# A change to a kernel

A Trainium2 kernel in Tile for eight cores. Each change is traced through the code before it is run; then its result is given, and at the end why.

## The inputs

From the reference program:

~~~python
kernel_name = 'mk_adj_resnorm_d2_adj_64_36567a'
def setup_float32(seed: int = 0):
    np.random.seed(seed)
    _w = jnp.asarray
    def _rec_inputs():
        import jax
        import jax.numpy as jnp
        _gk = jax.random.key(0)
        x = -0.0002928 + 1 * jax.random.normal(jax.random.fold_in(_gk, 1), (8, 2048, 64), jnp.float32)
        _w = (1.0 + jnp.arange(2048, dtype=jnp.float32)) ** -0.5
        _w = _w / _w.mean()
        _pij = jnp.clip(0.00390625 * _w[:, None] * _w[None, :], 0.0, 1.0)
        _a = jax.random.uniform(jax.random.fold_in(_gk, 2), (2048, 2048)) < _pij
        _a = jnp.logical_or(_a, jnp.swapaxes(_a, -1, -2))
        _a = jnp.logical_or(_a, jnp.eye(2048, dtype=bool))
        _af = _a.astype(jnp.float32)
        _af = _af / jnp.maximum(_af.sum(-1, keepdims=True), 1.0)
        adj = _af
        return x, adj
    x, adj = _rec_inputs()
    def _L0_gnn_setup():
        import jax, jax.numpy as jnp
        import numpy as np
        key = jax.random.key(0)
        ks = jax.random.split(key, 5)
        B, N, IN, OUT, K, D = (32, 2048, 64, 64, 3, 16)
        x = jax.random.normal(ks[0], (B, N, IN), dtype=jnp.float32)
        A = jax.random.uniform(ks[1], (N, N), dtype=jnp.float32)
        A = A / jnp.sum(A, axis=-1, keepdims=True)
        embedding = jax.random.normal(ks[2], (N, D), dtype=jnp.float32) * 0.3
        weight = jax.random.normal(ks[3], (D, K, IN, OUT), dtype=jnp.float32) * 0.1
        bias = jax.random.normal(ks[4], (D, OUT), dtype=jnp.float32) * 0.1
        return {'x': x, 'A': A, 'embedding': embedding, 'weight': weight, 'bias': bias}
    _L0_gnn_all = _L0_gnn_setup()
    _L0_gnn_in = {k: v for k, v in _L0_gnn_all.items() if k in ('embedding', 'weight', 'bias', )}
    del _L0_gnn_all
    def _L1_gnn_setup():
        import jax, jax.numpy as jnp
        import numpy as np
        CHEB_K = 3
        EMBED_DIM = 16
        DIM_IN = 64
        DIM_OUT = 64
        key = jax.random.key(0)
        k1, k2, k3, k4, k5 = jax.random.split(key, 5)
        B, N, C, D = (32, 2048, DIM_IN, EMBED_DIM)
        x = jax.random.normal(k1, (B, N, C), dtype=jnp.float32)
        node_embeddings = jax.random.normal(k2, (N, D), dtype=jnp.float32)
        lap = jax.random.normal(k3, (N, N), dtype=jnp.float32) / jnp.sqrt(jnp.float32(N))
        weights_pool = jax.random.normal(k4, (D, CHEB_K + 1, C, DIM_OUT), dtype=jnp.float32) * 0.05
        bias_pool = jax.random.normal(k5, (D, DIM_OUT), dtype=jnp.float32) * 0.05
        return {'x': x, 'node_embeddings': node_embeddings, 'lap': lap, 'weights_pool': weights_pool, 'bias_pool': bias_pool}
    _L1_gnn_all = _L1_gnn_setup()
    _L1_gnn_in = {k: v for k, v in _L1_gnn_all.items() if k in ('node_embeddings', 'weights_pool', 'bias_pool', )}
    del _L1_gnn_all
    return {
        "x": x,
        "adj": adj,
        "L0_gnn_embedding": _L0_gnn_in["embedding"],
        "L0_gnn_weight": _L0_gnn_in["weight"],
        "L0_gnn_bias": _L0_gnn_in["bias"],
        "L1_gnn_node_embeddings": _L1_gnn_in["node_embeddings"],
        "L1_gnn_weights_pool": _L1_gnn_in["weights_pool"],
        "L1_gnn_bias_pool": _L1_gnn_in["bias_pool"],
    }
def setup_inputs():
    return {k: jnp.asarray(v).astype(jnp.bfloat16) for k, v in setup_float32(0).items()}
~~~

## The kernel

This version passes the check below. Lines that stand in the diff are not repeated here, as marked.

~~~python
from concourse import mybir
import concourse.bass as bass
from concourse.masks import make_identity
BF = mybir.dt.bfloat16
F32 = mybir.dt.float32
ALU = mybir.AluOpType
AF = mybir.ActivationFunctionType
AX = mybir.AxisListType
GROUPS = [list(range(8))]
def input_shard_spec():
    return {}
class Kern:
    def __init__(self, tc, ins, outs, sb, ps):
        self.tc, self.nc, self.ins, self.out, self.sb, self.ps = tc, tc.nc, ins, outs[0], sb, ps
        self.flip = 0
    def evac(self, out, in_, scale=None, eng=None):
        nc = self.nc
        if eng is None:
            self.flip = (self.flip + 1) % 9
            eng = "s" if self.flip % 2 == 0 or self.flip == 1 else "v"
        if eng == "s":
            if scale is None:
                nc.scalar.copy(out, in_)
            else:
                nc.scalar.activation(out=out, in_=in_, func=AF.Copy, scale=scale)
        else:
            if scale is None:
                nc.vector.tensor_copy(out, in_)
            else:
                nc.vector.tensor_scalar(out=out, in0=in_, scalar1=scale, scalar2=None, op0=ALU.mult)
    def mm_bank(self):
        return self.ps.tile([128, 512], F32, name="mmb", tag="mm", bufs=4)
    def mm_bank_bf(self):
        return self.ps.tile([128, 1024], BF, name="mmt", tag="mm", bufs=4)
    def big_bank(self):
        return self.ps.tile([128, 512], F32, name="bigb", tag="big", bufs=4)
    def load(self):
        nc, sb, ins = self.nc, self.sb, self.ins
        pid = nc.sync.partition_id()
        own = bass.ds(pid * 2, 2)
        t = lambda shape, name, dt=BF: sb.tile(shape, dt, name=name)
        self.e_all = t([128, 16, 16], "e_all")
        self.e_own = [t([128, 2, 16], "e_own0"), t([128, 2, 16], "e_own1")]
        self.bias = [t([16, 64], "bias0"), t([16, 64], "bias1")]
# ... lines 45 to 91 stand in the diff
        nc.gpsimd.memset(self.XB[0][64:128, :, 0], 0.0)
        self.WA = [sb.tile([128, 128, 2, 64], BF, name="WA0", tag="WA"), None]
        self.WB = [t([128, 64, 2, 64], "WB0"), t([128, 128, 2, 64], "WB1")]
        self.AT = t([128, 16, 2, 128], "AT")
# ... lines 96 to 132 stand in the diff
                nc.tensor.transpose(
                    p[:, 128 * i : 128 * i + 128],
# ... lines 135 to 218 stand in the diff
        r = 64 + 32 * g
        ev = self.eT[0][r : r + 16].rearrange("p q (a j) -> p j q a", j=2)
        for k in range(4):
# ... lines 222 to 255 stand in the diff
            self.resid = [self.sb.tile([128, 128, 8], BF, name=f"resid{i}") for i in range(2)]
        for h in range(2):
            p = self.mm_bank_bf()
            for b in range(4):
                nc.tensor.transpose(p[:, 128 * b : 128 * b + 128], src(4 * h + b), self.ident[:])
            pv = p[:, 0:512].rearrange("p (b j) -> p b j", b=4)
            for q in range(2):
                self.evac(
                    self.XA[l][0:64, :, q, 4 * h : 4 * h + 4].rearrange("c j b -> c b j"),
                    pv[64 * q : 64 * q + 64], eng="s",
                )
            nc.vector.tensor_tensor(
                out=self.resid[l][:, :, 4 * h : 4 * h + 4].rearrange("p j b -> p b j"),
                in0=pv,
                in1=self.bT[l][:].unsqueeze(1).to_broadcast([128, 4, 128]),
                op=ALU.add,
            )
    def evac_T(self, dst, r0, h, pv, scale=None):
        for b2 in range(2):
            self.evac(
                dst[r0 : r0 + 64].rearrange("c j q (h k b) -> c h b k q j", h=2, k=2)[:, h, b2],
                pv[64 * b2 : 64 * b2 + 64], scale=scale, eng="sv"[b2],
            )
    def evac_T0(self, h, pv, scale):
        for jp in range(2):
            for b2 in range(2):
                self.evac(
                    self.XB[0][64 * jp : 64 * jp + 64, :, jp].rearrange("c a q (h k b) -> c h b k q a", h=2, k=2)[:, h, b2],
                    pv[64 * b2 : 64 * b2 + 64].rearrange("p k q (a j) -> p j k q a", j=2)[:, jp],
                    scale=scale, eng="sv"[b2],
                )
# ... lines 287 to 303 stand in the diff
            for k in range(2):
# ... lines 305 to 323 stand in the diff
            pv = p[:].rearrange("p (k q j) -> p k q j", k=2, q=2)
            for k in range(2):
                for t in range(16):
                    c0 = 256 * (t % 2) + 128 * k
                    nc.tensor.matmul(
# ... lines 329 to 336 stand in the diff
        for k in range(4):
            b = self.big_bank()
            nc.tensor.matmul(
                b[:], lhsT=self.ident[:],
                rhs=self.resid[l][:, 32 * k : 32 * k + 32].unsqueeze(2).to_broadcast([128, 32, 2, 8]),
                start=True, stop=False,
            )
            for j in range(32):
                J = 32 * k + j
                nc.tensor.matmul(
                    b[:, 16 * j : 16 * j + 16],
                    lhsT=self.WA[l][:, J].rearrange("p q o -> p (q o)"),
                    rhs=self.XA[l][:, J].rearrange("p q b -> p (q b)"),
                    start=False, stop=False,
                )
            y.append(b)
        hop()
        yT = sb.tile([128, 8, 128], BF, name=f"yT{l}", tag="yT")
        for k in range(4):
            b = y[k]
            n = 16 if l == 0 else 32
            w = 512 // n
            for j in range(n):
                J = n * k + j
                nc.tensor.matmul(
                    b[:, w * j : w * j + w],
                    lhsT=self.WB[l][:, J].rearrange("p q o -> p (q o)"),
                    rhs=self.XB[l][:, J].rearrange("p j q b -> p (j q b)" if l == 0 else "p q b -> p (q b)"),
                    start=False, stop=j == n - 1,
                )
            bv = b[:].rearrange("p (j q b) -> p q b j", q=2, b=8)
# ... lines 368 to 451 stand in the diff
~~~

## The check

Each version is built for the chip and then run in the instruction-level simulator with its race detector on. The run must end, and the outputs must be finite and agree with the reference within bounds. A version can fail by a data race, a semaphore race, a deadlock, NaN or inf, wrong values, a read of memory that it has not written, or a refusal by the build. The simulator fills memory that was never written with NaN and refuses most reads of bytes that still belong to an earlier tile. Tile gives a tile its slot at its first write; tiles of one tag take their slots in the order in which the code first writes them, while other ready work may be reordered; a deadlock over slots is found when the kernel is built.

## Change 1, to the kernel above

~~~diff
--- before.py
+++ after.py
@@ -45,47 +45,53 @@
         self.a_sb = sb.tile([128, 2, 2048], BF, name="a_sb", tag="apt")
         self.x_all = sb.tile([128, 8192], BF, name="x_all", tag="xall")
         self.xo = sb.tile([128, 8, 2, 64], BF, name="xo", tag="xo")
-        self.wraw = [sb.tile([128, 128, 64], BF, name="wraw0", tag="wr"), t([128, 128, 64], "wraw1")]
+        self.wr = t([128, 128, 64], "wr")
+        self.wrB = sb.tile([128, 128, 64], BF, name="wrB", tag="wrB")
         e0, e1 = ins["L0_gnn_embedding"], ins["L1_gnn_node_embeddings"]
-        for l in range(2):
-            nc.vector.memset(self.wraw[l][0:64, 64:128, :], 0.0)
-        nc.scalar.dma_start(out=self.e_all[:], in_=e1.rearrange("(j t) d -> j t d", t=16))
-        nc.sync.dma_start(out=self.e_own[0][:], in_=e0.rearrange("(j t) d -> j t d", t=16)[:, own, :])
-        nc.sync.dma_start(out=self.e_own[1][:], in_=e1.rearrange("(j t) d -> j t d", t=16)[:, own, :])
-        nc.sync.dma_start(out=self.a_sb[:], in_=ins["adj"].rearrange("(j t) m -> j t m", t=16)[:, own, :])
-        W0 = ins["L0_gnn_weight"]
-        W1 = ins["L1_gnn_weights_pool"]
-        for l, W in ((0, W0), (1, W1)):
-            f = W.rearrange("d k i o -> d (k i) o")
-            kb = 64 if l == 0 else 128
-            for g in range(2):
-                nc.scalar.dma_start(out=self.wraw[l][32 * g : 32 * g + 16], in_=f[:, 0:128, :])
-                nc.scalar.dma_start(out=self.wraw[l][32 * g + 16 : 32 * g + 32, 0:64], in_=f[:, 128:192, :])
-                nc.scalar.dma_start(out=self.wraw[l][64 + 32 * g : 80 + 32 * g, 0:kb], in_=f[:, 128 : 128 + kb, :])
-            if l == 0:
-                xv = self.x_all[:].rearrange("p (b f) -> p b f", b=8)
-                for h in range(2):
-                    nc.sync.dma_start(
-                        out=xv[:, 4 * h : 4 * h + 4],
-                        in_=ins["x"][4 * h : 4 * h + 4].rearrange("b (j t) c -> j b (t c)", t=16),
-                    )
-                nc.sync.dma_start(
-                    out=self.xo[:], in_=ins["x"].rearrange("b (j t) c -> j b t c", t=16)[:, :, own, :]
-                )
-                nc.scalar.dma_start(out=self.bias[0][:], in_=ins["L0_gnn_bias"][:, :])
-                nc.scalar.dma_start(out=self.bias[1][:], in_=ins["L1_gnn_bias_pool"][:, :])
-    def consts(self):
-        nc, sb = self.nc, self.sb
         self.ident = sb.tile([128, 128], BF, name="ident")
         make_identity(nc, self.ident[:])
-        self.cmat = sb.tile([128, 128], BF, name="cmat")
+        nc.gpsimd.memset(self.wr[:, 64:128, :], 0.0)
+        W0 = ins["L0_gnn_weight"].rearrange("d k i o -> d (k i) o")
+        W1 = ins["L1_gnn_weights_pool"].rearrange("d k i o -> d (k i) o")
+        xv = self.x_all[:].rearrange("p (b f) -> p b f", b=8)
+        nc.scalar.dma_start(out=self.e_all[:], in_=e1.rearrange("(j t) d -> j t d", t=16))
+        for l, n in ((0, "L0_gnn_bias"), (1, "L1_gnn_bias_pool")):
+            nc.scalar.dma_start(out=self.bias[l][:], in_=ins[n][:, :])
+        nc.sync.dma_start(out=self.e_own[1][:], in_=e1.rearrange("(j t) d -> j t d", t=16)[:, own, :])
+        nc.sync.dma_start(out=self.e_own[0][:], in_=e0.rearrange("(j t) d -> j t d", t=16)[:, own, :])
+        nc.sync.dma_start(out=self.a_sb[:], in_=ins["adj"].rearrange("(j t) m -> j t m", t=16)[:, own, :])
+        def x_half(h):
+            nc.sync.dma_start(
+                out=xv[:, 4 * h : 4 * h + 4],
+                in_=ins["x"][4 * h : 4 * h + 4].rearrange("b (j t) c -> j b (t c)", t=16),
+            )
+        x_half(0)
+        for g in range(2):
+            nc.sync.dma_start(out=self.wr[32 * g : 32 * g + 16], in_=W0[:, 0:128, :])
+            nc.sync.dma_start(out=self.wr[32 * g + 16 : 32 * g + 32, 0:64], in_=W0[:, 128:192, :])
+        x_half(1)
+        for g in range(2):
+            nc.sync.dma_start(out=self.wr[64 + 32 * g : 80 + 32 * g, 0:64], in_=W0[:, 128:192, :])
+        nc.sync.dma_start(
+            out=self.xo[:], in_=ins["x"].rearrange("b (j t) c -> j b t c", t=16)[:, :, own, :]
+        )
+        for g in range(4):
+            nc.sync.dma_start(out=self.wrB[32 * g : 32 * g + 16], in_=W1[:, 128:256, :])
+        self.W1 = W1
+    def load_W1A(self):
+        for g in range(4):
+            self.nc.sync.dma_start(out=self.wr[32 * g : 32 * g + 16], in_=self.W1[:, 0:128, :])
+            self.nc.sync.dma_start(out=self.wr[32 * g + 16 : 32 * g + 32, 0:64], in_=self.W1[:, 128:192, :])
+    def consts(self):
+        nc, sb = self.nc, self.sb
+        t = lambda shape, name, dt=BF: sb.tile(shape, dt, name=name)
+        self.cmat = t([128, 128], "cmat")
         nc.gpsimd.memset(self.cmat[:], 0.0)
         for q in range(2):
             nc.gpsimd.memset(self.cmat[64 * q : 64 * q + 64, 64 * q : 64 * q + 64], -1.0 / 64)
         nc.gpsimd.tensor_tensor(out=self.cmat[:], in0=self.cmat[:], in1=self.ident[:], op=ALU.add)
-        self.eps = sb.tile([128, 1], F32, name="eps")
+        self.eps = t([128, 1], "eps", F32)
         nc.vector.memset(self.eps[:], 1e-5)
-        t = lambda shape, name, dt=BF: sb.tile(shape, dt, name=name)
         self.XA = [sb.tile([128, 128, 2, 8], BF, name="XA0", tag="XA"), None]
         self.XB = [sb.tile([128, 64, 2, 2, 8], BF, name="XB0", tag="XB"), None]
         nc.gpsimd.memset(self.XB[0][0:64, :, 1], 0.0)
@@ -96,37 +102,32 @@
         self.eT = [t([128, 2, 128], "eT0"), t([128, 2, 128], "eT1")]
         self.eT_all = t([128, 2048], "eT_all")
         self.bT = [t([128, 128], "bT0"), t([128, 128], "bT1")]
-    def embed(self):
-        nc, sb = self.nc, self.sb
-        for l in range(2):
-            rep = sb.tile([128, 2, 4, 32], BF, name=f"erep{l}")
-            src = self.e_own[l][:].unsqueeze(2).to_broadcast([128, 2, 4, 16])
-            nc.vector.tensor_copy(rep[:, :, :, 0:16], src)
-            nc.vector.tensor_scalar(
-                out=rep[:, :, :, 16:32], in0=src, scalar1=-1.0, scalar2=None, op0=ALU.mult
-            )
-            p = self.mm_bank_bf()
-            for q in range(2):
-                nc.tensor.transpose(
-                    p[:, 128 * q : 128 * q + 128], rep[:, q].rearrange("p g d -> p (g d)"), self.ident[:]
-                )
-            self.evac(self.eT[l][:].rearrange("p q j -> p (q j)"), p[:, 0:256], eng="v")
-            p = self.mm_bank()
-            for q in range(2):
-                nc.tensor.matmul(
-                    p[64 * q : 64 * q + 64, 0:128],
-                    lhsT=self.bias[l][:],
-                    rhs=self.eT[l][0:16, q, :],
-                    start=True,
-                    stop=True,
-                    tile_position=(0, 64 * q),
-                )
-            self.evac(self.bT[l][:], p[:, 0:128], eng="v")
-        rep = sb.tile([128, 16, 4, 32], BF, name="erepall", tag="t1all")
-        nc.gpsimd.memset(rep[:], 0.0)
-        nc.vector.tensor_copy(
-            rep[:, :, :, 0:16], self.e_all[:].unsqueeze(2).to_broadcast([128, 16, 4, 16])
-        )
+    def embed_own(self, l):
+        nc, sb = self.nc, self.sb
+        rep = sb.tile([128, 2, 4, 32], BF, name=f"erep{l}")
+        src = self.e_own[l][:].unsqueeze(2).to_broadcast([128, 2, 4, 16])
+        nc.vector.tensor_copy(rep[:, :, :, 0:16], src)
+        nc.vector.tensor_scalar(out=rep[:, :, :, 16:32], in0=src, scalar1=-1.0, scalar2=None, op0=ALU.mult)
+        p = self.mm_bank_bf()
+        for q in range(2):
+            nc.tensor.transpose(
+                p[:, 128 * q : 128 * q + 128], rep[:, q].rearrange("p g d -> p (g d)"), self.ident[:]
+            )
+        self.evac(self.eT[l][:].rearrange("p q j -> p (q j)"), p[:, 0:256], eng="s")
+    def bias_T(self, l):
+        nc = self.nc
+        p = self.mm_bank()
+        for q in range(2):
+            nc.tensor.matmul(
+                p[64 * q : 64 * q + 64, 0:128],
+                lhsT=self.bias[l][:], rhs=self.eT[l][0:16, q, :],
+                start=True, stop=True, tile_position=(0, 64 * q),
+            )
+        self.evac(self.bT[l][:], p[:, 0:128], eng="v")
+    def embed_all(self):
+        nc, sb = self.nc, self.sb
+        rep = sb.tile([128, 16, 8, 16], BF, name="erepall", tag="t1all")
+        nc.vector.tensor_copy(rep[:], self.e_all[:].unsqueeze(2).to_broadcast([128, 16, 8, 16]))
         for half in range(2):
             p = self.mm_bank_bf()
             for i in range(8):
@@ -135,84 +136,72 @@
                     rep[:, 8 * half + i].rearrange("p g d -> p (g d)"),
                     self.ident[:],
                 )
-            self.evac(self.eT_all[:, 1024 * half : 1024 * half + 1024], p[:])
-    def transposed_slices(self, src, dst):
-        nc = self.nc
-        for t4 in range(4):
-            p = self.mm_bank_bf()
-            pv = p[:].rearrange("p (t q j) -> p t q j", t=4, q=2)
-            for tt in range(4):
-                for q in range(2):
-                    nc.tensor.transpose(pv[:, tt, q], src(q, 4 * t4 + tt), self.ident[:])
-            self.evac(dst[:, 4 * t4 : 4 * t4 + 4].rearrange("p t q j -> p (t q j)"), p[:])
-    def softmax_q(self, q):
-        nc, sb = self.nc, self.sb
-        if q == 0:
-            self.P = sb.tile([128, 2, 2048], BF, name="P", tag="P")
+            self.evac(self.eT_all[:, 1024 * half : 1024 * half + 1024], p[:], eng="vs"[half])
+    def transposed_slices(self, src, dst, t4, eng):
+        nc = self.nc
+        p = self.mm_bank_bf()
+        pv = p[:].rearrange("p (t q j) -> p t q j", t=4, q=2)
+        for tt in range(4):
+            for q in range(2):
+                nc.tensor.transpose(pv[:, tt, q], src(q, 4 * t4 + tt), self.ident[:])
+        self.evac(dst[:, 4 * t4 : 4 * t4 + 4].rearrange("p t q j -> p (t q j)"), p[:], eng=eng)
+    def softmax(self):
+        nc, sb = self.nc, self.sb
+        self.P = sb.tile([128, 2, 2048], BF, name="P", tag="P")
+        mx = sb.tile([128, 2, 5], F32, name="mx")
+        st = sb.tile([128, 2, 4], F32, name="smst")
+        nc.vector.memset(mx[:, :, 4:5], 0.0)
         banks = []
-        mx = sb.tile([128, 5], F32, name=f"mx{q}")
-        st = sb.tile([128, 4], F32, name=f"smst{q}")
-        nc.vector.memset(mx[:, 4:5], 0.0)
-        for g in range(4):
-            b = self.big_bank()
-            nc.tensor.matmul(
-                b[:],
-                lhsT=self.eT[1][32 * g : 32 * g + 16, q, :],
-                rhs=self.eT_all[32 * g : 32 * g + 16, 512 * g : 512 * g + 512],
-                start=True,
-                stop=True,
-                tile_position=(32 * g, 0),
-            )
-            banks.append(b)
-        for g in range(4):
-            nc.vector.reduce_max(out=mx[:, g : g + 1], in_=banks[g][:], axis=AX.X)
-        nc.vector.reduce_max(out=st[:, 0:1], in_=mx[:], axis=AX.X, negate=False)
-        nc.vector.tensor_scalar(out=st[:, 0:1], in0=st[:, 0:1], scalar1=-1.0, scalar2=None, op0=ALU.mult)
-        for g in range(4):
-            nc.scalar.activation(
-                out=self.P[:, q, 512 * g : 512 * g + 512], in_=banks[g][:], func=AF.Exp, bias=st[:, 0:1]
-            )
-        nc.scalar.activation(out=st[:, 1:2], in_=st[:, 0:1], func=AF.Exp)
-        nc.vector.tensor_scalar(
-            out=self.P[:, q], in0=self.P[:, q], scalar1=st[:, 1:2], scalar2=None,
-            op0=ALU.max, op1=ALU.add, accum_out=st[:, 2:3],
-        )
-        nc.vector.reciprocal(st[:, 3:4], st[:, 2:3])
-        nc.gpsimd.tensor_scalar(
-            out=self.P[:, q], in0=self.P[:, q], scalar1=st[:, 3:4], scalar2=None, op0=ALU.mult
-        )
-    def wgen_A(self, l, g, i):
+        for q in range(2):
+            for g in range(4):
+                b = self.big_bank() if q == 0 else self.mm_bank()
+                nc.tensor.matmul(
+                    b[:],
+                    lhsT=self.eT[1][32 * g : 32 * g + 16, q, :],
+                    rhs=self.eT_all[32 * g : 32 * g + 16, 512 * g : 512 * g + 512],
+                    start=True, stop=True, tile_position=(32 * g, 0),
+                )
+                banks.append(b)
+        for q in range(2):
+            for g in range(4):
+                nc.vector.reduce_max(out=mx[:, q, g : g + 1], in_=banks[4 * q + g][:], axis=AX.X)
+            nc.vector.reduce_max(out=st[:, q, 0:1], in_=mx[:, q], axis=AX.X)
+            nc.vector.tensor_scalar(
+                out=st[:, q, 0:1], in0=st[:, q, 0:1], scalar1=-1.0, scalar2=None, op0=ALU.mult
+            )
+            nc.scalar.activation(out=st[:, q, 1:2], in_=st[:, q, 0:1], func=AF.Exp)
+            for g in range(4):
+                nc.scalar.activation(
+                    out=self.P[:, q, 512 * g : 512 * g + 512], in_=banks[4 * q + g][:],
+                    func=AF.Exp, bias=st[:, q, 0:1],
+                )
+        self.st = st
+    def softmax_norm(self):
+        nc, st = self.nc, self.st
+        for q in range(2):
+            nc.vector.tensor_scalar(
+                out=self.P[:, q], in0=self.P[:, q], scalar1=st[:, q, 1:2], scalar2=None,
+                op0=ALU.max, op1=ALU.add, accum_out=st[:, q, 2:3],
+            )
+            nc.vector.reciprocal(st[:, q, 3:4], st[:, q, 2:3])
+            nc.gpsimd.tensor_scalar(
+                out=self.P[:, q], in0=self.P[:, q], scalar1=st[:, q, 3:4], scalar2=None, op0=ALU.mult
+            )
+    def wgen(self, l, raw, W, g, rows, o, eng):
         nc = self.nc
         b = self.big_bank()
-        o = 32 * g + 2 * i
         for k in range(2):
             nc.tensor.matmul(
                 b[:, 256 * k : 256 * k + 256],
-                lhsT=self.wraw[l][32 * g : 32 * g + 32, :, o + k],
-                rhs=self.eT[l][32 * g : 32 * g + 32].rearrange("p q j -> p (q j)"),
+                lhsT=raw[32 * g : 32 * g + rows, :, o + k],
+                rhs=self.eT[l][32 * g : 32 * g + rows].rearrange("p q j -> p (q j)"),
                 start=True, stop=True, tile_position=(32 * g, 0),
             )
         return lambda: self.evac(
-            self.WA[l][:, :, :, o : o + 2].rearrange("p j q o -> p o q j"),
-            b[:].rearrange("p (o q j) -> p o q j", o=2, q=2),
+            W[:, :, :, o : o + 2].rearrange("p j q o -> p o q j"),
+            b[:].rearrange("p (o q j) -> p o q j", o=2, q=2), eng=eng,
         )
-    def wgen_B1(self, g, i):
-        nc = self.nc
-        b = self.big_bank()
-        o = 32 * g + 2 * i
-        r = 64 + 32 * g
-        for k in range(2):
-            nc.tensor.matmul(
-                b[:, 256 * k : 256 * k + 256],
-                lhsT=self.wraw[1][r : r + 16, :, o + k],
-                rhs=self.eT[1][r : r + 16].rearrange("p q j -> p (q j)"),
-                start=True, stop=True, tile_position=(r, 0),
-            )
-        return lambda: self.evac(
-            self.WB[1][:, :, :, o : o + 2].rearrange("p j q o -> p o q j"),
-            b[:].rearrange("p (o q j) -> p o q j", o=2, q=2),
-        )
-    def wgen_B0(self, g, i):
+    def wgen_B0(self, g, i, eng):
         nc = self.nc
         b = self.big_bank()
         o = 32 * g + 4 * i
@@ -222,34 +211,31 @@
             for jp in range(2):
                 nc.tensor.matmul(
                     b[64 * jp : 64 * jp + 64, 128 * k : 128 * k + 128],
-                    lhsT=self.wraw[0][r : r + 16, 0:64, o + k],
+                    lhsT=self.wr[r : r + 16, 0:64, o + k],
                     rhs=ev[:, jp],
                     start=True, stop=True, tile_position=(r, 64 * jp),
                 )
         return lambda: self.evac(
             self.WB[0][:, :, :, o : o + 4].rearrange("p a q o -> p o q a"),
-            b[:].rearrange("p (o q a) -> p o q a", o=4, q=2),
+            b[:].rearrange("p (o q a) -> p o q a", o=4, q=2), eng=eng,
         )
-    def bursts(self, l):
-        out = []
-        def run(fs):
-            for e in [f() for f in fs]:
-                e()
-        if l == 0:
-            for i in range(0, 16, 2):
-                out.append(lambda i=i: run([lambda g=g, k=k: self.wgen_A(0, g, i + k) for k in range(2) for g in range(2)]))
-            for i in range(0, 8, 2):
-                out.append(lambda i=i: run([lambda g=g, k=k: self.wgen_B0(g, i + k) for k in range(2) for g in range(2)]))
+    def unit(self, kind, i):
+        if kind == "A0":
+            es = [self.wgen(0, self.wr, self.WA[0], g, 32, 32 * g + 4 * i + 2 * k, "sv"[g]) for k in range(2) for g in range(2)]
+        elif kind == "B0":
+            es = [self.wgen_B0(g, 2 * i + k, "sv"[g]) for k in range(2) for g in range(2)]
+        elif kind == "B1":
+            es = [self.wgen(1, self.wrB, self.WB[1], g, 16, 16 * g + 2 * i, "svsv"[g]) for g in range(4)]
         else:
-            for i in range(0, 16, 2):
-                out.append(lambda i=i: run([lambda g=g, k=k: self.wgen_B1(g, i + k) for k in range(2) for g in range(2)]))
-            for i in range(0, 16, 2):
-                out.append(lambda i=i: run([lambda g=g, k=k: self.wgen_A(1, g, i + k) for k in range(2) for g in range(2)]))
-        return out
-    def fill(self, n):
+            es = [self.wgen(1, self.wr, self.WA[1], g, 32, 16 * g + 2 * i, "svsv"[g]) for g in range(4)]
+        for e in es:
+            e()
+    def fill(self, n=1):
         for _ in range(n):
             if self.filler:
                 self.filler.pop(0)()
+    def units(self, kind, n0, n1):
+        return [lambda i=i: self.unit(kind, i) for i in range(n0, n1)]
     def own_inputs(self, l, src):
         nc = self.nc
         if l == 0:
@@ -287,17 +273,23 @@
     def natural(self, l, rhs):
         nc, tc, sb = self.nc, self.tc, self.sb
         t1 = sb.tile([128, 2, 2, 256], BF, name=f"t1own{l}", tag="t1own")
-        for h in range(2):
-            p = self.mm_bank()
-            for q in range(2):
-                for t in range(16):
-                    nc.tensor.matmul(
-                        p[:, 256 * q : 256 * q + 256], lhsT=self.AT[:, t, q], rhs=rhs(h, t),
-                        start=t == 0, stop=t == 15,
-                    )
-                self.evac(t1[:, h, q], p[:, 256 * q : 256 * q + 256], eng="sv"[q])
-                self.fill(1)
-        t1_all = self.gather(t1, "t1all")
+        every = sb.tile([128, 8, 2, 512], BF, name="t1all", tag="t1all")
+        with tc.collective(replica_groups=GROUPS, shared_outs=[every[:]], sems=2) as cc:
+            for h in range(2):
+                p = self.mm_bank()
+                for q in range(2):
+                    for t in range(16):
+                        nc.tensor.matmul(
+                            p[:, 256 * q : 256 * q + 256], lhsT=self.AT[:, t, q], rhs=rhs(h, t),
+                            start=t == 0, stop=t == 15,
+                        )
+                        if t == 7:
+                            self.fill()
+                    self.evac(t1[:, h, q], p[:, 256 * q : 256 * q + 256], eng="sv"[q])
+                    if q == 0:
+                        self.fill()
+                self.send(cc, every, t1, h)
+                self.fill()
         for h in range(2):
             p = self.mm_bank_bf()
             pv = p[:, 0:512].rearrange("p (k q j) -> p k q j", k=2, q=2)
@@ -305,19 +297,14 @@
                 for q in range(2):
                     nc.tensor.transpose(pv[:, k, q], t1[:, h, q, 128 * k : 128 * k + 128], self.ident[:])
             self.evac_T(self.XA[l], 64, h, pv)
-        return t1_all
-    def gather(self, mine, tag):
-        tc = self.tc
-        every = self.sb.tile([128, 8, 2, 512], BF, name=tag, tag=tag)
-        with tc.collective(replica_groups=GROUPS, shared_outs=[every[:]], sems=2) as cc:
-            for h in range(2):
-                inc = cc.remote_dma_broadcast_einops(
-                    every[:, :, h], mine[:, h].rearrange("p q f -> p (q f)"),
-                    remote_sem=cc.sems[h], repeat="R p f -> S p R f",
-                )
-                cc.wait_inc(cc.sems[h], inc, acquire=[every[:, :, h]])
         return every
-    def hop_T(self, every, right, done, fill=0):
+    def send(self, cc, every, mine, h):
+        inc = cc.remote_dma_broadcast_einops(
+            every[:, :, h], mine[:, h].rearrange("p q f -> p (q f)"),
+            remote_sem=cc.sems[h], repeat="R p f -> S p R f",
+        )
+        cc.wait_inc(cc.sems[h], inc, acquire=[every[:, :, h]])
+    def hop_T(self, every, right, done):
         nc = self.nc
         for h in range(2):
             p = self.mm_bank()
@@ -329,8 +316,12 @@
                         pv[:, k], lhsT=every[:, t // 2, h, c0 : c0 + 128], rhs=right[:, t],
                         start=t == 0, stop=t == 15,
                     )
-                self.fill(fill)
+                    if t == 7:
+                        self.fill()
+                if k == 0:
+                    self.fill()
             done(h, pv)
+            self.fill()
     def apply_ln(self, l, hop):
         nc, sb = self.nc, self.sb
         y = []
@@ -368,84 +359,97 @@
             for q in range(2):
                 self.evac(yT[64 * q : 64 * q + 64, :, 32 * k : 32 * k + 32], bv[64 * q : 64 * q + 64, q], eng="sv"[q])
         res = sb.tile([128, 2, 2, 256], BF, name=f"xn{l}", tag="xn")
-        for h in range(2):
-            p = self.mm_bank()
-            for b in range(4):
-                nc.tensor.matmul(
-                    p[:, 128 * b : 128 * b + 128], lhsT=yT[:, 4 * h + b], rhs=self.cmat[:], start=True, stop=True
-                )
-            sq = sb.tile([128, 8, 64], BF, name=f"sq{l}{h}", tag=f"sq{h}")
-            ss = sb.tile([128, 3, 8], F32, name=f"ss{l}{h}")
-            pv = p[:].rearrange("p (a c) -> p a c", c=64)
-            nc.scalar.activation(out=sq[:], in_=pv, func=AF.Square)
-            nc.vector.reduce_sum(out=ss[:, 0], in_=sq[:], axis=AX.X)
-            nc.scalar.activation(out=ss[:, 1], in_=ss[:, 0], func=AF.Sqrt, scale=1.0 / 64, bias=self.eps[:])
-            nc.vector.reciprocal(ss[:, 2], ss[:, 1])
-            nc.vector.tensor_tensor(
-                out=res[:, h].rearrange("p q (b c) -> p b q c", b=4),
-                in0=p[:].rearrange("p (b q c) -> p b q c", b=4, q=2),
-                in1=ss[:, 2].rearrange("p (b q) -> p b q", b=4).unsqueeze(3).to_broadcast([128, 4, 2, 64]),
-                op=ALU.mult,
-            )
-        return res
+        every = sb.tile([128, 8, 2, 512], BF, name="xall", tag="xall")
+        with self.tc.collective(replica_groups=GROUPS, shared_outs=[every[:]], sems=2) as cc:
+            ps, ss = [], []
+            for h in range(2):
+                p = self.mm_bank()
+                for b in range(4):
+                    nc.tensor.matmul(
+                        p[:, 128 * b : 128 * b + 128], lhsT=yT[:, 4 * h + b], rhs=self.cmat[:], start=True, stop=True
+                    )
+                sq = sb.tile([128, 8, 64], BF, name=f"sq{l}{h}", tag=f"sq{h}")
+                s_ = sb.tile([128, 3, 8], F32, name=f"ss{l}{h}")
+                nc.scalar.activation(out=sq[:], in_=p[:].rearrange("p (a c) -> p a c", c=64), func=AF.Square)
+                nc.vector.reduce_sum(out=s_[:, 0], in_=sq[:], axis=AX.X)
+                nc.scalar.activation(out=s_[:, 1], in_=s_[:, 0], func=AF.Sqrt, scale=1.0 / 64, bias=self.eps[:])
+                ps.append(p)
+                ss.append(s_)
+            for h in range(2):
+                nc.vector.reciprocal(ss[h][:, 2], ss[h][:, 1])
+                nc.vector.tensor_tensor(
+                    out=res[:, h].rearrange("p q (b c) -> p b q c", b=4),
+                    in0=ps[h][:].rearrange("p (b q c) -> p b q c", b=4, q=2),
+                    in1=ss[h][:, 2].rearrange("p (b q) -> p b q", b=4).unsqueeze(3).to_broadcast([128, 4, 2, 64]),
+                    op=ALU.mult,
+                )
+                self.send(cc, every, res, h)
+        return res, every
     def run(self):
         nc, sb = self.nc, self.sb
         self.load()
         self.consts()
-        self.embed()
-        self.filler = self.bursts(0)
-        self.softmax_q(0)
-        self.fill(2)
-        self.softmax_q(1)
-        self.fill(2)
-        self.transposed_slices(lambda q, t: self.a_sb[:, q, t::16], self.AT)
+        E = mybir.EngineType
+        with self.tc.manual_schedule(engines={E.PE, E.Activation, E.DVE, E.Pool, E.SP}):
+            self.body()
+    def body(self):
+        nc, sb = self.nc, self.sb
+        self.embed_own(1)
+        self.embed_all()
+        self.embed_own(0)
+        self.softmax()
+        for t4 in range(4):
+            self.transposed_slices(lambda q, t: self.a_sb[:, q, t::16], self.AT, t4, "sv"[t4 % 2])
+        self.softmax_norm()
+        nc.scalar.activation(out=self.eps_junk(), in_=self.eps[:], func=AF.Sqrt)
+        for l in range(2):
+            self.bias_T(l)
+        xv = self.x_all[:].rearrange("p (b t c) -> p b t c", b=8, t=16)
+        self.filler = self.units("A0", 0, 8) + self.units("B0", 0, 4)
+        t1 = self.natural(0, lambda h, t: xv[:, 4 * h : 4 * h + 4, t, :])
         self.own_inputs(0, lambda b: self.xo[:, b].rearrange("p q c -> p (q c)"))
-        xv = self.x_all[:].rearrange("p (b t c) -> p b t c", b=8, t=16)
-        t1 = self.natural(0, lambda h, t: xv[:, 4 * h : 4 * h + 4, t, :])
-        self.fill(99)
-        self.filler = self.bursts(1)[:8]
-        self.fill(3)
-        self.apply0(t1)
-    def apply0(self, t1):
-        sb = self.sb
+        self.PT = sb.tile([128, 16, 2, 128], BF, name="PT", tag="apt")
+        PTs = [
+            lambda t4=t4: self.transposed_slices(
+                lambda q, t: self.P[:, q, 128 * t : 128 * t + 128], self.PT, t4, "sv"[t4 % 2]
+            )
+            for t4 in range(4)
+        ]
+        self.filler.append(self.load_W1A)
+        self.filler += PTs[0:2] + self.units("B1", 0, 2)
         hop0 = lambda: self.hop_T(t1, self.AT, lambda h, pv: self.evac_T0(h, pv, 2.0))
-        xn = self.apply_ln(0, hop0)
+        xn, x1 = self.apply_ln(0, hop0)
         self.XA[1] = sb.tile([128, 128, 2, 8], BF, name="XA1", tag="XA")
         self.XB[1] = sb.tile([128, 128, 2, 8], BF, name="XB1", tag="XB")
         self.WA[1] = sb.tile([128, 128, 2, 64], BF, name="WA1", tag="WA")
-        self.filler += self.bursts(1)[8:]
-        x1 = self.gather(xn, "xall")
-        self.fill(4)
-        xc = self.sb.tile([128, 8, 2, 64], BF, name="xc", tag="xo")
+        self.filler += PTs[2:] + self.units("B1", 2, 8)
+        self.fill(6)
+        self.filler += self.units("A1", 0, 8)
+        t1 = self.natural(1, lambda h, t: x1[:, t // 2, h, 256 * (t % 2) : 256 * (t % 2) + 256])
+        xc = sb.tile([128, 8, 2, 64], BF, name="xc", tag="xo")
         for h in range(2):
-            self.nc.gpsimd.tensor_copy(
+            nc.gpsimd.tensor_copy(
                 xc[:, 4 * h : 4 * h + 4].rearrange("p b q c -> p q b c"),
                 xn[:, h].rearrange("p q (b c) -> p q b c", b=4),
             )
+        self.hop_T(x1, self.PT, lambda h, pv: self.evac_T(self.XB[1], 64, h, pv))
         self.own_inputs(1, lambda b: xc[:, b].rearrange("p q c -> p (q c)"))
-        self.PT = sb.tile([128, 16, 2, 128], BF, name="PT", tag="apt")
-        self.transposed_slices(lambda q, t: self.P[:, q, 128 * t : 128 * t + 128], self.PT)
-        t1 = self.natural(1, lambda h, t: x1[:, t // 2, h, 256 * (t % 2) : 256 * (t % 2) + 256])
-        self.hop_T(x1, self.PT, lambda h, pv: self.evac_T(self.XB[1], 64, h, pv), fill=2)
         self.fill(99)
         hop1 = lambda: self.hop_T(t1, self.AT, lambda h, pv: self.evac_T(self.XB[1], 0, h, pv, 2.0))
-        xn = self.apply_ln(1, hop1)
-        every = self.gather(xn, "xall")
-        nc, sb = self.nc, self.sb
+        xn, every = self.apply_ln(1, hop1)
         for h in range(2):
-            o = sb.tile([128, 4, 16, 64], BF, name=f"ost{h}", tag=["P", "wr"][h])
-            nc.vector.tensor_copy(
-                o[:].rearrange("p b (R q) c -> p R q b c", q=2)[:, :, 0],
-                every[:, :, h].rearrange("p R (q b c) -> p R q b c", q=2, b=4)[:, :, 0],
-            )
-            nc.gpsimd.tensor_copy(
-                o[:].rearrange("p b (R q) c -> p R q b c", q=2)[:, :, 1],
-                every[:, :, h].rearrange("p R (q b c) -> p R q b c", q=2, b=4)[:, :, 1],
-            )
+            o = sb.tile([128, 4, 16, 64], BF, name=f"ost{h}", tag=["P", "wrB"][h])
+            for q, e in ((0, nc.vector), (1, nc.gpsimd)):
+                e.tensor_copy(
+                    o[:].rearrange("p b (R q) c -> p R q b c", q=2)[:, :, q],
+                    every[:, :, h].rearrange("p R (q b c) -> p R q b c", q=2, b=4)[:, :, q],
+                )
             nc.sync.dma_start(
                 out=self.out[4 * h : 4 * h + 4].rearrange("b (j t) c -> j b (t c)", t=16),
                 in_=o[:].rearrange("p b t c -> p b (t c)"),
             )
+    def eps_junk(self):
+        return self.sb.tile([128, 1], F32, name="junk")[:]
 def kernel(tc, ins, outs):
     with tc.sbuf_pool(name="sb", bufs=1) as sb, tc.psum_pool(name="ps", bufs=1) as ps:
         Kern(tc, ins, outs, sb, ps).run()
~~~

### Trace

1. The diff in order.
- load(): `wr` (16 KiB per partition) and tag `wrB` replace `wraw`; `ident` moves here; DMAs are re-queued; `load_W1A` is added.
- consts(): only helper forms change.
- embed_own, bias_T and embed_all split the old `embed`; `erepall` becomes [128,16,8,16].
- softmax(): both q together, four banks of tag "big" and four of tag "mm"; softmax_norm is separate.
- wgen, wgen_B0, unit, fill and units replace the bursts.
- natural(), send() and hop_T(): sends per half, and fixed `self.fill()` calls.
- apply_ln(): the collective moves inside, with a two-pass norm.
- run/body: a manual schedule over five engines, and new filler lists.

2. Is every byte of `wr` written before it is read? The Pool memset zeroes `wr[:, 64:128, :]` on all partitions. The W0 DMAs fill rows 0-15 and 32-47 over 0:128, rows 16-31 and 48-63 over 0:64, and rows 64-79 and 96-111 over 0:64. A0 reads rows 32g to 32g+31 for g = 0, 1: rows 16-31 get 0:64 from DMA and 64:128 from the memset. B0 reads `self.wr[r : r + 16, 0:64, o + k]` with r = 64 or 96, which is written. Rows 80-95 over 0:64 are not read until `load_W1A` has written every group. The coverage holds.

3. Output columns. A0: o = 32g+4i+2k plus 0 or 1; i = 0 gives 0..3 in group 0, i = 4 gives 16..19, and i = 7 with g = 1 gives 60..63. B0: o = 32g+4(2i+k) with four columns; i = 3, k = 1, g = 1 gives 60..63. A1 and B1: 16g+2i plus 0 or 1; g = 3, i = 7 gives 62, 63. All 64 columns appear once. B1 reads 16 rows of `wrB`, written by the four W1 DMAs `W1[:, 128:256, :]`.

4. Embedding. `rep[:, 8 * half + i]` is 8×16 = 128 columns, so each transpose is 128×128 and eight fill the 1024-column bf16 bank. Softmax reads `eT_all[32 * g : 32 * g + 16, ...]`; the copy now writes the embedding in every group of 16, so those rows hold e.

5. Softmax banks. q = 0 takes four "big" tiles and q = 1 four "mm" tiles. Tag "mm" has four slots, so embedding tiles must be gone first; each has its evacuation written before. The exps that free the eight banks follow without needing another bank, and the transposed_slices calls come after them. `mx[:, :, 4:5]` gets its memset and 0..3 get reduce_max. This closes.

6. How far does the filler run in `natural(0)`? The list is `self.units("A0", 0, 8) + self.units("B0", 0, 4)`, 12 entries. For each h: `if t == 7: self.fill()` runs for q = 0 and q = 1 (2), `if q == 0: self.fill()` adds 1, and the call after `send` adds 1. That is 4 per h and 8 in all. All eight A0 units are consumed; the four B0 units stay. Each A0 unit takes four "big" banks and evacuates all four before the next unit, so the tag recycles there.

7. own_inputs(0) has no fill. body() then appends `load_W1A`, two PT slices and two B1 units behind the four B0, giving nine entries, and calls `apply_ln(0, hop0)`.

8. Which banks are live when hop0 begins? apply_ln first does, for k in range(4), `b = self.big_bank()`, an identity matmul with `start=True, stop=False`, 32 WA matmuls, and `y.append(b)`. That is four tiles of tag "big", first written here. `big_bank` is declared `bufs=4`, so all four slots belong to y[0..3]. Then `hop()` runs. After it, the loop over `b = y[k]` issues the WB matmuls into `b` and the evacuation into `yT`. Each y tile therefore has accesses after the hop, and no slot is free before them.

9. Does the hop ask for a "big" slot? At h = 0, k = 0, t = 7, hop_T calls `self.fill()`, which pops B0 unit 0. `unit("B0", 0)` runs wgen_B0 for two k and two g, each starting with `b = self.big_bank()` and matmuls into it. The first of those matmuls is the fifth "big" tile after apply_ln's start, so it needs the slot of y[0].

10. Could y[0] be released first? Its last readers are the evacuations after its WB matmuls, which read `lhsT=self.WB[l][:, J]` over all 64 output columns. Those columns are written only by the B0 evacuations, which wait on B0 matmuls, which wait on y[0]'s slot. The chain is: B0 matmul → slot of y[0] → evacuation of y[0] → WB matmul → WB[0] → B0 evacuation → B0 matmul. Reordering cannot break it, since the WB matmuls need the data itself. Written order closes the ring too: under manual_schedule the rest of hop0 and the WB matmuls follow the B0 matmuls on the tensor engine.

11. Was there a stage that avoided this? The removed `self.fill(99)` before apply0 drained A0 and B0 ahead of apply_ln, and the old hop0 used `fill=0`. Both are gone: hop_T fills unconditionally, and nothing drains B0 between natural(0) and apply_ln. The four banks stay held through the hop.

12. Remaining places, briefly. `self.fill(99)` still precedes hop1, so layer 1's filler is empty while its y banks are held. The "apt" slot passes from `a_sb` to `PT` after the AT transposes. `ost` in tag `wrB` is written after B1 has finished reading. In apply_ln the two `p` tiles occupy two of four "mm" slots. Per h, reduce_sum and Sqrt write `s_` before the second loop reads it. The new elementwise Pool work touches SBUF only, which suits the Trainium skill's rule that GpSimd cannot reach PSUM. How the collective context accepts fills inside it is not shown.

13. Weighing: steps 8 to 10 give a closed cycle over tag "big", present on every schedule and met at the first fill of hop0. No printed line gives an earlier certain fault. Since a slot deadlock is found when the kernel is built, the forecast is a deadlock before any value is computed.

Verdict before the run: it deadlocks (chance of passing: 4 in 100).

### Result

The version deadlocked.

~~~text
concourse.bass_interp.DeadlockException: Deadlock detected!
Tile bigb_678 (needed by I-679, InstMatmult from kernel.py::212) is waiting for a slot of tag 'big' of pool 'ps' (bufs=4); all of that tag's slots are held by bigb_533, bigb_567, bigb_601, bigb_635.
If the tiles on a line above must be live at the same time, raise bufs= for their tag or give some of them another tag.
Core 0, ins I-680, InstMatmult from kernel.py::212 deadlocked waiting for instruction I-679, InstMatmult from kernel.py::212 to start in instruction I-680
Core 0, ins I-681, InstMatmult from kernel.py::212 deadlocked waiting for instruction I-679, InstMatmult from kernel.py::212 to start in instruction I-681
Core 0, ins I-683, InstMatmult from kernel.py::212 deadlocked waiting for instruction I-681, InstMatmult from kernels/tile_own_5
~~~

## Trying a fix

Steps 8 to 10 found it: bigb_678 is the first B0 tile of hop0, and bigb_533, 567, 601 and 635 are y[0..3]. B0 must drain before apply_ln(0). The queued B1 units also take "big" banks, so they must wait until y is released; load_W1A and PT slices may stay.

~~~diff
--- before.py
+++ after.py
@@ -416,6 +416,7 @@
             for t4 in range(4)
         ]
+        self.fill(99)
         self.filler.append(self.load_W1A)
-        self.filler += PTs[0:2] + self.units("B1", 0, 2)
+        self.filler += PTs[0:2]
         hop0 = lambda: self.hop_T(t1, self.AT, lambda h, pv: self.evac_T0(h, pv, 2.0))
         xn, x1 = self.apply_ln(0, hop0)
@@ -423,5 +424,5 @@
         self.XB[1] = sb.tile([128, 128, 2, 8], BF, name="XB1", tag="XB")
         self.WA[1] = sb.tile([128, 128, 2, 64], BF, name="WA1", tag="WA")
-        self.filler += PTs[2:] + self.units("B1", 2, 8)
+        self.filler += PTs[2:] + self.units("B1", 0, 8)
         self.fill(6)
         self.filler += self.units("A1", 0, 8)
~~~

With B0 drained, hop0 pops only load_W1A and two PT slices; each slice takes one "mm" bank beside the hop's own. Afterwards fill(6) leaves four B1 units, natural(1) takes those and four A1, and the hop over PT takes the last four A1. All columns are still produced once. The remaining risk is a fault hidden behind the deadlock, such as collective buffers or ordering under the manual schedule; it looks smaller than the evidence for a pass. Chance of passing: 80 in 100.

The patched version passed the check.

The run confirms that the patched version builds and passes the check; it was not run on a chip. For the check, the patch cures the fault: no unit that needs a "big" bank is left for `hop0`. It places the B0 units before that hop, and the one B1 unit that the hop would have popped after it. Moving `hop()` ahead of the y tiles is another possible mend. Neither hunk was tested alone.

## Why change 1 failed

The rule comes from the code's `bufs=4` and the message's slot rule: a tile waits while other tiles hold every slot of its tag. Here the holders' own release needs the waiting unit's result in `WB[0]`, so the cycle closes by data. Before the change, `self.fill(99)` drained the layer-0 units, and `hop0` left `hop_T` at `fill=0`, so the queued B1 bursts were not popped inside it.

On a chip. The build stops while the instructions are being ordered, so no program exists and nothing reaches a chip.

The trace in hindsight. Steps 8 to 10 decided it, and they hold. Recounted against the code, the first list's 12 entries, the 8 fills in `natural(0)` and the nine entries at `apply_ln(0, hop0)` agree with steps 6 and 7. With 8 fills in the hop, the first B1 unit would also be popped there, which the trace did not follow; the patch moves it as well.

Step 12 left open how the collective context takes fills inside it. The patched version keeps those fills in `natural`, so the check accepts them. Steps 2 to 5 found no fault, and the patched version keeps those lines too.

To carry over. When a change lets queued work run at fill points, list which tiles of each pool tag are held across each point, and check whether the work popped there needs that tag and whether the holders' release needs its result or comes behind it on an engine whose order is fixed. Here a removed drain and a newly unconditional fill met while all four "big" slots were held.
